# A change to a kernel

A Trainium2 kernel in Tile for eight cores. Each change is traced through the code before it is run; then its result is given, and at the end why.

## The inputs

From the reference program:

~~~python
kernel_name = 'mk_xattn_ffn_d1_seqx_r4_0a30d2'
~~~

The reference program's inputs, by name, type and shape, before any split over the cores:

~~~text
x: bfloat16 [128, 128, 256]
ctx_1024: bfloat16 [128, 128, 256]
L0_xattn_wq: bfloat16 [256, 256]
L0_xattn_wk: bfloat16 [256, 256]
L0_xattn_wv: bfloat16 [256, 256]
L0_xattn_wo: bfloat16 [256, 256]
L0_ffn_W_in: bfloat16 [256, 1024]
L0_ffn_b_in: bfloat16 [1024]
L0_ffn_W_out: bfloat16 [1024, 256]
L0_ffn_b_out: bfloat16 [256]
~~~

## The kernel

This version passes the check below.

~~~python
import math
import ml_dtypes
import numpy as np
from concourse import mybir, bass
from concourse.libnrt import PhysicalAddress, get_dma_mask_from_physical, logical_to_physical_core_id
from concourse.kernels.custom_comms.operand import DstId, remote_transfer
BF = mybir.dt.bfloat16
F32 = mybir.dt.float32
I16 = mybir.dt.int16
U16 = mybir.dt.uint16
A = mybir.AluOpType
AX = mybir.AxisListType
AF = mybir.ActivationFunctionType
ET = mybir.EngineType
ALL = ("core_a", "core_b", "hbm")
GROUPS = [list(range(8))]
NB = 16
NP = NB // 2
HQ_V = (0, 1, 2, 6, 10, 14)
CH = [(b, 1) for b in range(16)]
NCH = len(CH)
EPS = 1e-5
BL = [[2 * k, 2 * k + 1] for k in range(8)]
ON_V = (7,)
MM_V = (5, 6, 7)
SHIFT_G = ()
PERIOD = 3000
WINDOW = 6
ABS_S = 5
NORM_S = {g: 1 for g in range(7)}
W0 = 12000
SWAP = 1300
ARR = {"cst": 2550, "wk": 3300, "wq": 4070, "wv": 5820, "x0": 2320, "c0": 2950, "x1": 3700, "c1": 4850, "wf": 5450, "x2": 4450, "c2": 6620, "x3": 7000, "c3": 7400, "wo": 7800, "cst2": 6220}
ORDER = """
bnx_0 C_0 cen wka rs_0 cf_0 bnx_1 wqm fr_0 rs_1 K_0 bnx_2 wqa w1 C_1 k_0 X_0 fr_1 w2 xf_0 sw_0 wva C_2 cf_1 X_1
bnx_3 Q_0 cf_2 w3 K_1 ld4 q_0 wom C_3 xf_1 sa_0 K_2 k_1 Q_1 rs_2 sb_0 w4 sw_1 R0_0 R1_0 fr_2 q_1 top0_0 V_0 ld5
woa w5 C_4 bnx_4 v_0 X_2 xf_2 top1_0 cf_3 Q_2 k_2 im_0 rs_4 sa_1 K_3 q_2 sb_1 ld6 C_5 bnx_5 w5b R1_1 df_0 fr_4
w6 sw_2 R0_1 cf_5 V_1 sa_2 rs_5 ex_0 cf_4 top1_1 dm0 X_4 v_1 K_4 sm_0 rs_3 top0_1 k_3 ld7 K_5 xf_4 rc_0 dm1 fr_5
eq_0 sw_3 k_4 Q_4 sb_2 w7 fr_3 im_1 bnx_6 V_2 k_5 sw_4 df_1 q_4 R0_2 wt_0 eq_1 X_5 ex_1 R1_2 v_2 top0_2 X_3 ld8
xf_5 bnx_7 xf_3 sw_5 Q_5 mm_0 Q_3 sm_1 sa_4 q_5 sb_4 dm2 q_3 rs_7 rc_1 sa_5 T_0 R1_4 top1_2 mt_0 R0_4 rs_6 V_4
sb_5 Z_0 sa_3 v_4 C_6 df_2 sb_3 R1_5 fr_6 zf_0 R0_5 top1_4 V_3 cf_6 wt_1 O_0 im_2 ex_2 top0_5 v_3 R0_3 top0_4
x2_0 dm3 K_6 mm_1 im_4 bn2_0 X_6 k_6 V_5 xf_6 df_4 R1_3 eq_4 sw_6 fr_7 T_1 v_5 sm_2 top1_5 Q_6 rs2_0 mt_1 rc_2
q_6 eq_2 Z_1 df_5 top1_3 C_7 ex_4 wt_2 zf_1 dm4 X_7 cf_7 nm2_0 sm_4 O_1 sa_6 xf_7 rc_4 top0_3 K_7 ex_5 n21_0
wt_4 sb_6 Q_7 x2_1 n20_0 R0_6 k_7 im_3 im_5 sm_5 V_6 eq_3 ab_0 top0_6 sw_7 N_0 mm_4 q_7 R1_6 eq_5 dm5 xT_0
top1_6 v_6 df_3 T_4 mm_2 ex_3 sa_7 mt_4 sm_3 rc_5 im_6 rc_3 sb_7 Z_4 df_6 wt_5 T_2 eq_6 ex_6 zf_4 R1_7 sm_6
bn2_1 V_7 mt_2 O_4 v_7 rc_6 top1_7 rs2_1 R0_7 x2_4 Z_2 mm_5 dm6 top0_7 zf_2 wt_6 T_5 mt_5 O_2 df_7 im_7 nm2_1
n20_1 ex_7 n21_1 bn2_4 Z_5 ab_1 wt_3 N_1 mm_6 zf_5 sm_7 am_1 xT_1 T_6 rc_7 O_5 eq_7 mt_6 wt_7 mm_3 x2_2 dm7 Z_6
x2_5 zf_6 mm_7 rs2_4 T_3 bn2_5 T_7 mt_3 O_6 w8 mt_7 nm2_4 n20_4 rs2_5 bn2_2 Z_3 n21_4 Z_7 x2_6 N_4 n20_5 rs2_2
zf_3 nm2_5 bn2_6 n21_5 O_3 zf_7 nm2_2 am_5 rs2_6 N_5 n21_2 O_7 n20_2 x2_3 n20_6 xT_4 spin bn2_3 x2_7 ab_2 nm2_6
N_2 bn2_7 rs2_3 ab_4 n21_6 am_2 rs2_7 nm2_3 n20_3 xT_2 N_6 am_6 n21_3 n21_7 ab_3 n20_7 N_3 am_7 xT_6 N_7 xT_3
am_3 am_4 xT_7 ae_4 xT_5
""".split()
class Plan:
    HOP = {"E": 200, "S": 165, "V": 165, "G": 165, "D": 165}
    def __init__(self, banks):
        self.ops, self.banks = {}, banks
    def op(self, key, eng, dur, fn, deps=(), at=0, bank=None, g=0, due=None, lat=0):
        self.ops[key] = dict(eng=eng, dur=dur, fn=fn, deps=list(deps), at=at, bank=bank, g=g, due=due, lat=lat)
    def run(self):
        assert sorted(ORDER) == sorted(self.ops)
        free, end, plan = {}, {}, []
        bank_free, holder = [0.0] * self.banks, {}
        for k in ORDER:
            o = self.ops[k]
            t = max([o["at"], free.get(o["eng"], 0)] + [end[q] + (0 if self.ops[q]["eng"] == o["eng"] else self.HOP[self.ops[q]["eng"]]) for q in o["deps"]])
            b = None
            if o["bank"]:
                t = max(t, min(bank_free))
                b = max((j for j in range(self.banks) if bank_free[j] <= t), key=lambda j: bank_free[j])
                bank_free[b] = math.inf
                holder[o["bank"]] = b
            free[o["eng"]] = t + o["dur"]
            end[k] = t + o["dur"] + o["lat"]
            if k in holder:
                bank_free[holder.pop(k)] = end[k] + self.HOP[o["eng"]]
            plan.append((t, k, b))
        return plan, max(end.values())
    def emit(self):
        for _, k, b in self.run()[0]:
            o = self.ops[k]
            o["fn"](b) if o["bank"] else o["fn"]()
def input_shard_spec():
    return {
        "x": (ALL, None, None),
        "ctx_1024": (ALL, None, None),
        "L0_ffn_W_in": (None, ALL),
        "L0_ffn_W_out": (ALL, None),
    }
def _constants():
    t = np.arange(128.0)
    basis = np.zeros((128, 128))
    inv = np.zeros((128, 128))
    g1 = np.zeros((128, 128))
    g2 = np.zeros((128, 128))
    for w in range(64):
        a = (1 if w == 0 else 2) / 128
        c, s = np.cos(2 * np.pi * w * t / 128), np.sin(2 * np.pi * w * t / 128)
        basis[:, w] = c
        inv[:, w] = a * c
        g1[w] = a * c
        if w == 0:
            alt = np.cos(np.pi * t)
            basis[:, 64] = alt
            inv[:, 64] = alt / 128
            g1[64] = alt / 128
        else:
            basis[:, 64 + w] = s
            inv[:, 64 + w] = a * s
            g1[64 + w] = a * c
            g2[w] = -a * s
            g2[64 + w] = a * s
    p = np.arange(128)
    shift = (p[:, None] // 8 - np.arange(16)[None, :]) % 16
    mask = (np.arange(128)[None, :] // 16) == (p[:, None] % 8)
    return np.concatenate([basis, np.eye(128), g1, g2, inv, mask, shift], 1).astype(np.float32)
def kernel(tc, ins, outs):
    nc = tc.nc
    x, ctx, out = ins["x"], ins["ctx_1024"], outs[0]
    wq, wk, wv, wo = (ins["L0_xattn_w" + k] for k in "qkvo")
    w_in, b_in, w_out, b_out = (ins["L0_ffn_" + k] for k in ("W_in", "b_in", "W_out", "b_out"))
    V, S, G, T = nc.vector, nc.scalar, nc.gpsimd, nc.tensor
    cst = _constants()
    NC = cst.shape[1]
    table = nc.inline_tensor(cst.astype(ml_dtypes.bfloat16), name="xattn_tables")
    with tc.sbuf_pool(name="keep", bufs=1) as keep:
        cc_t = keep.tile([128, NC], BF, name="cst")
        xin = [keep.tile([128, 4, 256], BF, name=f"xin{g}") for g in range(4)]
        cin = [keep.tile([128, 4, 256], BF, name=f"cin{g}") for g in range(4)]
        x2 = [keep.tile([128, 2, 256], BF, name=f"x2_{k}") for k in range(NP)]
        xT = [keep.tile([128, 2, 512], BF, name=f"xT{g}") for g in range(4)]
        bo = keep.tile([128, 256], BF, name="bo")
        bi_b = keep.tile([128, 8], BF, name="bi_b")
        bi = keep.tile([128, 8], F32, name="bi")
        wmine = keep.tile([128, 514], BF, name="wmine")
        wall = keep.tile([128, 8, 514], BF, name="wall")
        ama = [keep.tile([128, 8, len(BL) + 1 - ABS_S if k == 0 else 1], F32, name=f"ama{k}") for k in range(2)]
        amx = [keep.tile([128, 1, len(BL) + 1 - ABS_S if k == 0 else 1], F32, name=f"amx{k}") for k in range(2)]
        ones_b = keep.tile([128, 128], BF, name="ones_b")
        sc1 = keep.tile([128, 8], F32, name="sc1")
        ostage = [keep.tile([128, n, 256], BF, name=f"ost{c}") for c, (_, n) in enumerate(CH)]
        every = [keep.tile([128, 7, n, 256], BF, name=f"every{c}") for c, (_, n) in enumerate(CH)]
        fbas = cc_t[:, 0:128]
        ident = cc_t[:, 128:256]
        g12 = [cc_t[:, 256:384], cc_t[:, 384:512]]
        ginv = cc_t[:, 512:640]
        mask = cc_t[:, 640:768].rearrange("p (h j) -> p h j", h=8)
        shift = cc_t[:, 768:784]
        wqr, wkr, wvr, wor = (keep.tile([128, 2, 256], BF, name=f"w{k}r") for k in "qkvo")
        wir = keep.tile([128, 2, 128], BF, name="wir")
        wur = keep.tile([128, 256], BF, name="wur")
        def load(eng, t, src, g, lo=0, hi=4):
            eng.dma_start(out=t[g][:, lo:hi], in_=src[4 * g + lo:4 * g + hi].rearrange("b t d -> t b d"))
        wsrc = lambda w_: w_.rearrange("(c p) n -> p c n", p=128)
        first = keep.tile([128, 2], F32, name="first")
        V.memset(first[:, 0:1], 0.0)
        S.activation(out=first[:, 1:2], in_=first[:, 0:1], func=AF.Exp)
        load(nc.sync, xin, x, 0, 0, 2)
        nc.sync.dma_start(out=cc_t[:, 0:256], in_=table[:, 0:256])
        load(nc.sync, cin, ctx, 0, 0, 2)
        nc.sync.dma_start(out=wkr[:], in_=wsrc(wk))
        load(nc.sync, xin, x, 0, 2, 4)
        nc.sync.dma_start(out=wqr[:], in_=wsrc(wq))
        load(nc.sync, xin, x, 1, 0, 2)
        load(nc.sync, cin, ctx, 0, 2, 4)
        nc.sync.dma_start(out=wir[:], in_=wsrc(w_in))
        nc.sync.dma_start(out=wur[:], in_=w_out[:, :])
        nc.sync.dma_start(out=wvr[:], in_=wsrc(wv))
        nc.sync.dma_start(out=cc_t[:, 256:], in_=table[:, 256:])
        load(nc.sync, cin, ctx, 1, 0, 2)
        load(nc.sync, xin, x, 1, 2, 4)
        load(nc.sync, cin, ctx, 1, 2, 4)
        nc.sync.dma_start(out=wor[:], in_=wsrc(wo))
        def late_load(k):
            if k < NP:
                load(nc.sync, xin, x, k // 2, k % 2 * 2, k % 2 * 2 + 2)
                load(nc.sync, cin, ctx, k // 2, k % 2 * 2, k % 2 * 2 + 2)
            else:
                nc.sync.dma_start(out=bo[:], in_=b_out[:].unsqueeze(0).to_broadcast([128, 256]))
                with nc.allow_non_contiguous_dma(reason="a small bias"):
                    nc.sync.dma_start(out=bi_b[:], in_=b_in.rearrange("(c p) -> p c", p=128))
        wqp, wkp = (keep.tile([128, 2, 256], BF, name=f"w{k}p") for k in "qk")
        wvp = keep.tile([128, 2, 256], BF, name="wvp")
        wof = keep.tile([128, 2, 256], BF, name="wof")
        V.memset(ones_b[:], 1.0)
        with tc.collective(replica_groups=GROUPS, shared_outs=[wall[:], ama[0][:], ama[1][:]] + [e[:] for e in every], sems=3 + NCH) as cc:
            def send(k, dst, src, pat):
                D["inc", k] = cc.remote_dma_broadcast_einops(dst, src, remote_sem=cc.sems[k], repeat=pat)
            def spread(k, dst, src, pat):
                inc = cc.remote_dma_broadcast_einops(dst, src, remote_sem=cc.sems[k], repeat=pat)
                cc.wait_inc(cc.sems[k], inc, acquire=[dst])
            anch = keep.tile([128, 64], BF, name="anch")
            def global_max(k, psum, tag, pd):
                ps = psum.tile([128, 129], F32, name=f"gp{k}", tag=tag, bufs=1)
                V.memset(ps[:, 128:129], 1e-8)
                V.memset(anch[:], 1.0)
                for _ in range(14):
                    T.matmul(pd[:, 0:64], lhsT=ones_b[:], rhs=anch[:], start=True, stop=True)
                spread(1 + k, ama[k][:], amx[k][:, 0, :], "R p c -> S p R c")
                m = keep.tile([128, 1], F32, name=f"gm{k}")
                V.tensor_reduce(out=m[:], in_=ama[k][:], axis=AX.XY, op=A.max)
                d = keep.tile([128, 128], BF, name=f"gd{k}")
                V.tensor_scalar(out=d[:], in0=ident, scalar1=m[:], scalar2=None, op0=A.mult)
                T.matmul(ps[:, 0:128], lhsT=ones_b[:], rhs=d[:], start=True, stop=True)
                a = keep.tile([128, 1], F32, name=f"ga{k}")
                V.tensor_reduce(out=a[:], in_=ps[:], axis=AX.X, op=A.max)
                r = keep.tile([128, 1], F32, name=f"gr{k}")
                V.reciprocal(out=r[:], in_=a[:])
                return a, r
            def to_int(out, in_, r):
                V.tensor_scalar(out=out, in0=in_, scalar1=r[:], scalar2=32767.0, op0=A.mult, op1=A.mult)
            def clip_int(out, in_):
                V.tensor_scalar(out=out, in0=in_, scalar1=-32768.0, scalar2=32767.0, op0=A.max, op1=A.min)
            with tc.psum_pool(name="pa", bufs=1) as pp, tc.sbuf_pool(name="work", bufs=4) as wk_pool:
                tl = wk_pool.tile
                mhalf = keep.tile([128, 4], F32, name="mhalf")
                noff = keep.tile([128, 128], BF, name="noff")
                cen = keep.tile([128, 128], BF, name="cen")
                mone = keep.tile([128, 2], F32, name="mone")
                G.memset(mhalf[:], -0.5)
                G.memset(mone[:], -1.0)
                G.memset(noff[:], -1.0 / 256)
                pd = pp.tile([128, 512], F32, name="pdum", tag="dum", bufs=1)
                def spin(n_, rhs, ps):
                    w_ = rhs.shape[-1]
                    for _ in range(n_):
                        T.matmul(ps[:, 0:w_], lhsT=ones_b[:], rhs=rhs, start=True, stop=True)
                spin(26, ones_b[:], pd)
                xs = lambda b: xin[b // 4][:, b % 4, :]
                cs = lambda b: cin[b // 4][:, b % 4, :]
                x2s = lambda b: x2[b // 2][:, b % 2, :]
                D = {}
                top_abs = keep.tile([128, 2, 256], BF, name="top_abs")
                P = Plan(7)
                pt_ = lambda shape, dt, name, bank: pp.tile(shape, dt, name=name, tag=f"b{bank}", bufs=1)
                def centre():
                    V.tensor_scalar(out=cen[:], in0=ident, scalar1=1.0 / 256, scalar2=None, op0=A.subtract)
                def wq_mm(bank):
                    pw = D["wq"] = pt_([128, 2, 256], F32, "pwq", bank)
                    for c in range(2):
                        for e in range(2):
                            T.matmul(pw[:, c, :], lhsT=cen[:] if c == e else noff[:], rhs=wqr[:, e, :], start=e == 0, stop=e == 1)
                def permute(eng, dst, src, c, h2, hd):
                    pat = "p (hp h2 dh) -> p h2 dh hp" if hd == "dh hp" else "p (hp h2 dh) -> p h2 hp dh"
                    s_ = src[:, c, :].rearrange(pat, h2=2, dh=16)[:, h2]
                    d_ = dst[:, c, h2 * 128:h2 * 128 + 128]
                    d_ = d_.rearrange("p (dh hp) -> p dh hp", hp=8) if hd == "dh hp" else d_.rearrange("p (hp dh) -> p hp dh", hp=8)
                    eng(out=d_, in_=s_)
                def perm_all(eng, dst, src, hd):
                    for c in range(2):
                        for h2 in range(2):
                            permute(eng, dst, src() if callable(src) else src, c, h2, hd)
                def wof_mm(bank):
                    pw = D["wof"] = pt_([128, 2, 256], F32, "pw", bank)
                    for h2 in range(2):
                        T.matmul(pw[:, h2, :], lhsT=ginv, rhs=wor[:, h2, :], start=True, stop=True)
                P.op("cen", "V", 150, centre, at=ARR["cst"], due=1800)
                P.op("wqm", "E", 524, wq_mm, ["cen"], at=ARR["wq"], bank="wqa", due=2000)
                P.op("wqa", "S", 632, lambda: perm_all(S.copy, wqp, D["wq"], "dh hp"), ["wqm"], due=2100)
                P.op("wka", "V", 540, lambda: perm_all(V.tensor_copy, wkp, wkr, "dh hp"), at=ARR["wk"], due=2200)
                P.op("wva", "G", 920, lambda: perm_all(G.tensor_copy, wvp, wvr, "hp dh"), at=ARR["wv"], due=3500)
                P.op("wom", "E", 262, wof_mm, at=ARR["wo"], bank="woa", due=12000)
                P.op("woa", "S", 478, lambda: S.copy(out=wof[:], in_=D["wof"][:]), ["wom"], due=12500)
                wa, wam, ws = (keep.tile([128, 2], F32, name=n_) for n_ in ("wa", "wam", "ws"))
                wi16 = keep.tile([128, 2, 256], I16, name="wi16")
                wsi = keep.tile([128, 1], F32, name="wsi")
                wib = keep.tile([128, 2, 256], BF, name="wib")
                def w_t(bank):
                    pt = D["pt"] = pt_([128, 2, 128], BF, "pt", bank)
                    for c in range(2):
                        T.transpose(pt[:, c, :], wir[:, c, :], ident)
                def w_max():
                    V.tensor_reduce(out=wam[:, 0:1], in_=D["pt"][:], axis=AX.XY, op=A.max, apply_absolute_value=True)
                    V.tensor_reduce(out=wam[:, 1:2], in_=wur[:], axis=AX.X, op=A.max, apply_absolute_value=True)
                def w_scale():
                    G.tensor_scalar(out=wa[:], in0=wam[:], scalar1=1e-8, scalar2=None, op0=A.max)
                    G.tensor_tensor(out=ws[:], in0=wa[:], in1=mone[:], op=A.pow)
                    G.tensor_scalar(out=ws[:], in0=ws[:], scalar1=127.0, scalar2=None, op0=A.mult)
                    G.tensor_scalar(out=wsi[:], in0=wa[:, 1:2], scalar1=1.0 / 127, scalar2=None, op0=A.mult)
                def w_int():
                    S.activation(out=wi16[:, 0, :], in_=D["pt"][:].rearrange("p c d -> p (c d)"), func=AF.Copy, scale=ws[:, 0:1])
                    S.activation(out=wi16[:, 1, :], in_=wur[:], func=AF.Copy, scale=ws[:, 1:2])
                def w_fin():
                    G.tensor_scalar(out=wib[:], in0=wi16[:], scalar1=-128.0, scalar2=127.0, op0=A.max, op1=A.min)
                def w_out():
                    S.activation(out=wmine[:, 256:512], in_=wib[:, 1, :], func=AF.Copy, scale=wsi[:])
                    S.copy(out=wmine[:, 512:514], in_=wam[:])
                def w_t2(bank):
                    pt = D["pt2"] = pt_([128, 2, 128], BF, "pt2", bank)
                    for c in range(2):
                        T.transpose(pt[:, c, :], wib[:, 0, c * 128:c * 128 + 128], ident)
                for k in range(4, NP + 1):
                    P.op(f"ld{k}", "D", 800, lambda k=k: late_load(k), ["ld%d" % (k - 1)] if k > 4 else [], lat=1700, at=6500 if k == 4 else 0, due=6500 + 2500 * (k - 4))
                P.op("w1", "E", 131, w_t, at=ARR["wf"], bank="w4", due=W0)
                P.op("w2", "V", 670, w_max, ["w1"], due=W0 + 500)
                P.op("w3", "G", 1500, w_scale, ["w2"], due=W0 + 500)
                P.op("w4", "S", 800, w_int, ["w3"], due=W0 + 1000)
                P.op("w5", "G", 1880, w_fin, ["w4"], due=W0 + 1500)
                P.op("w5b", "S", 495, w_out, ["w5"], due=W0 + 1500)
                P.op("w6", "E", 131, w_t2, ["w5"], bank="w7", due=W0 + 1500)
                P.op("w7", "S", 270, lambda: S.copy(out=wmine[:, 0:256], in_=D["pt2"][:].rearrange("p c f -> p (c f)")), ["w6"], due=W0 + 2000)
                P.op("w8", "G", 100, lambda: send(0, wall[:], wmine[:], "R p c -> S p R c"), ["w7", "w5b", f"wt_{len(BL) - 1}"], due=W0 + 2500)
                def stats(st, n, src):
                    mv = tl([128, n, 2], F32, name="mv" + st, tag="mv" + st, bufs=8)
                    s6 = tl([128, n, 6], F32, name="st" + st, tag="st" + st)
                    for i in range(n):
                        V.bn_stats(out=s6[:, i, :], in_=src(i))
                    for i in range(n):
                        V.bn_aggr(out=mv[:, i, :], in_=s6[:, i, :])
                    return mv
                def rstd(st, n, mv):
                    r = tl([128, n], F32, name="r" + st, tag="r" + st, bufs=8)
                    G.tensor_scalar(out=r[:], in0=mv[:, :, 1], scalar1=EPS, scalar2=None, op0=A.add)
                    G.tensor_tensor(out=r[:], in0=r[:], in1=mhalf[:, :n], op=A.pow)
                    return r
                def group(g, bl):
                    n = len(bl)
                    d = {}
                    k_ = lambda s_, *i: "_".join([s_, str(g)] + [str(j) for j in i])
                    def op(key, eng, dur, fn, deps=(), **kw):
                        P.op(k_(key), eng, dur, fn, [k_(q) if q[0] != "!" else q[1:] for q in deps], g=g, **kw)
                    def bnx():
                        d["mv"] = stats("a", n, lambda i: xs(bl[i]))
                    def rs():
                        d["r"] = rstd("a", n, d["mv"])
                    def fr():
                        f = d["f"] = tl([128, n, 128], BF, name="f", bufs=6)
                        if g == 0:
                            for i in range(n):
                                V.tensor_scalar(out=f[:, i, :], in0=fbas, scalar1=d["r"][:, i:i + 1], scalar2=None, op0=A.mult)
                        else:
                            G.tensor_tensor(out=f[:], in0=fbas.unsqueeze(1).to_broadcast([128, n, 128]), in1=d["r"][:].unsqueeze(2).to_broadcast([128, n, 128]), op=A.mult)
                    def x_mm(bank):
                        p = d["pX"] = pt_([128, n, 2, 128], F32, "pX", bank)
                        for i, b in enumerate(bl):
                            for c in range(2):
                                T.matmul(p[:, i, c, :], lhsT=xs(b)[:, c * 128:c * 128 + 128], rhs=d["f"][:, i, :], start=True, stop=True)
                    def c_mm(bank):
                        p = d["pC"] = pt_([128, n, 2, 128], F32, "pC", bank)
                        for i, b in enumerate(bl):
                            for c in range(2):
                                T.matmul(p[:, i, c, :], lhsT=cs(b)[:, c * 128:c * 128 + 128], rhs=fbas, start=True, stop=True)
                    def evac(dst, src, shape):
                        def f():
                            t = d[dst] = tl(shape, BF, name=dst, bufs=dict(v=6, cf=6, k=6, q=5).get(dst, 4))
                            S.copy(out=t[:], in_=d[src][:])
                        return f
                    def k_mm(bank):
                        p = d["pK"] = pt_([128, n, 256], F32, "pK", bank)
                        for i in range(n):
                            for c in range(2):
                                T.matmul(p[:, i, :], lhsT=d["cf"][:, i, c, :], rhs=wkp[:, c, :], start=c == 0, stop=c == 1)
                    def q_mm(bank):
                        p = d["pQ"] = pt_([128, n, 256], F32, "pQ", bank)
                        for i in range(n):
                            for c in range(2):
                                T.matmul(p[:, i, :], lhsT=d["xf"][:, i, c, :], rhs=wqp[:, c, :], start=c == 0, stop=c == 1)
                    def swap():
                        d["ks"] = tl([128, n, 256], BF, name="ks", bufs=5)
                        nc.sync.dma_start(out=d["ks"][0:64], in_=d["k"][64:128])
                        nc.sync.dma_start(out=d["ks"][64:128], in_=d["k"][0:64])
                    def v_mm(bank):
                        p = d["pV"] = pt_([128, 2, n, 128], F32, "pV", bank)
                        for h2 in range(2):
                            for c in range(2):
                                T.matmul(p[:, h2, :, :], lhsT=wvp[:, c, h2 * 128:h2 * 128 + 128], rhs=d["cf"][:, :, c, :], start=c == 0, stop=c == 1)
                    def prod(a):
                        def f():
                            if a == 0:
                                d["sp"] = tl([128, 2, n, 256], BF, name="sp")
                            V.tensor_tensor(out=d["sp"][:, a, :, :], in0=d["q"][:], in1=d["k" if a == 0 else "ks"][:], op=A.mult)
                        return f
                    def corr(i):
                        def f(bank):
                            p = d["pR", i] = pt_([128, 2, 128], F32, "pR", bank)
                            for h2 in range(2):
                                for a in range(2):
                                    T.matmul(p[:, h2, :], lhsT=d["sp"][:, a, i, h2 * 128:h2 * 128 + 128], rhs=g12[a], start=a == 0, stop=a == 1)
                        return f
                    def top(i):
                        def f():
                            if "mx" not in d:
                                d["mx"] = tl([128, 2 * n, 8], F32, name="mx")
                                d["ix"] = tl([128, 2 * n, 8], U16, name="ix")
                            for h2 in range(2):
                                V.max(out=d["mx"][:, 2 * i + h2, :], in_=d["pR", i][:, h2, :])
                            for h2 in range(2):
                                V.max_index(out=d["ix"][:, 2 * i + h2, :], in_max=d["mx"][:, 2 * i + h2, :], in_values=d["pR", i][:, h2, :])
                        return f
                    m = 2 * n
                    E, ed = (V, "V") if g in ON_V else (G, "G")
                    def diff():
                        t = d["df"] = tl([128, m, 4], F32, name="df")
                        E.tensor_tensor(out=t[:], in0=d["mx"][:, :, 0:4], in1=d["mx"][:, :, 0:1].to_broadcast([128, m, 4]), op=A.subtract)
                    def low4():
                        im = d["im"] = tl([128, m, 4], U16, name="im")
                        V.tensor_scalar(out=im[:], in0=d["ix"][:, :, 0:4], scalar1=15, scalar2=None, op0=A.bitwise_and)
                    def onehot():
                        im = d["im"]
                        t = d["eq"] = tl([128, 4 * m, 16], BF, name="eq")
                        V.tensor_tensor(out=t[:], in0=im[:].rearrange("p a i -> p (a i)").unsqueeze(2).to_broadcast([128, 4 * m, 16]),
                                        in1=shift.unsqueeze(1).to_broadcast([128, 4 * m, 16]), op=A.is_equal)
                    def expo():
                        t = d["ex"] = tl([128, m, 4], F32, name="ex")
                        S.activation(out=t[:], in_=d["df"][:], func=AF.Exp)
                    def total():
                        d["sm"] = tl([128, m], F32, name="sm")
                        V.tensor_reduce(out=d["sm"][:], in_=d["ex"][:], axis=AX.X, op=A.add)
                    def recip():
                        rc = d["rc"] = tl([128, m, 1], F32, name="rc")
                        V.reciprocal(out=rc[:, :, 0], in_=d["sm"][:])
                    def weigh():
                        wt = tl([128, m, 4], F32, name="wt")
                        E.tensor_tensor(out=wt[:], in0=d["ex"][:], in1=d["rc"][:].to_broadcast([128, m, 4]), op=A.mult)
                        ew = tl([128, m, 4, 16], F32, name="ew", bufs=2)
                        E.tensor_tensor(out=ew[:].rearrange("p a i j -> p (a i) j"), in0=d["eq"][:], in1=wt[:].rearrange("p a i -> p (a i)").unsqueeze(2).to_broadcast([128, 4 * m, 16]), op=A.mult)
                        e2 = tl([128, m, 2, 16], F32, name="e2", bufs=2)
                        E.tensor_tensor(out=e2[:], in0=ew[:, :, 0:2, :], in1=ew[:, :, 2:4, :], op=A.add)
                        ck = d["ck"] = tl([128, m, 16], BF, name="ck")
                        E.tensor_tensor(out=ck[:], in0=e2[:, :, 0, :], in1=e2[:, :, 1, :], op=A.add)
                    def widen():
                        t = d["mm"] = tl([128, m, 8, 16], BF, name="mm")
                        (V if g in MM_V else G).tensor_tensor(out=t[:], in0=d["ck"][:].unsqueeze(2).to_broadcast([128, m, 8, 16]), in1=mask.unsqueeze(1).to_broadcast([128, m, 8, 16]), op=A.mult)
                    def t_mm(bank):
                        p = d["pT"] = pt_([128, m, 128], BF, "pT", bank)
                        for a in range(m):
                            T.transpose(p[:, a, :], d["mm"][:, a].rearrange("p h j -> p (h j)"), ident)
                    def z_mm(bank):
                        p = d["pZ"] = pt_([128, m, 128], F32, "pZ", bank)
                        for a in range(m):
                            T.matmul(p[:, a, :], lhsT=d["v"][:, a % 2, a // 2, :], rhs=d["mt"][:, a, :], start=True, stop=True)
                    def o_mm(bank):
                        p = d["pO"] = pt_([128, n, 256], F32, "pO", bank)
                        for i, b in enumerate(bl):
                            T.matmul(p[:, i, :], lhsT=ident, rhs=xs(b), start=True, stop=False)
                            for h2 in range(2):
                                T.matmul(p[:, i, :], lhsT=d["zf"][:, 2 * i + h2, :], rhs=wof[:, h2, :], start=False, stop=h2 == 1)
                    def x2_ev():
                        o = x2[bl[0] // 2][:, bl[0] % 2:bl[0] % 2 + n, :]
                        S.copy(out=o, in_=d["pO"][:])
                    def bn2():
                        d["mv2"] = stats("b", n, lambda i: x2s(bl[i]))
                    def rs2():
                        r = d["r2"] = rstd("b", n, d["mv2"])
                    def shift2():
                        t = d["nm2"] = tl([128, n], F32, name="nm2")
                        if g in SHIFT_G:
                            G.tensor_tensor(out=t[:], in0=d["mv2"][:, :, 0], in1=d["r2"][:], op=A.mult)
                            G.tensor_scalar(out=t[:], in0=t[:], scalar1=-1.0, scalar2=None, op0=A.mult)
                        else:
                            V.scalar_tensor_tensor(out=t[:], in0=d["mv2"][:, :, 0], scalar=-1.0, in1=d["r2"][:], op0=A.mult, op1=A.mult)
                    def norm2(i, eng):
                        def f():
                            if "xn" not in d:
                                d["xn"] = tl([128, n, 256], BF, name="xn")
                            if eng == "V":
                                V.tensor_scalar(out=d["xn"][:, i, :], in0=x2s(bl[i]), scalar1=d["mv2"][:, i, 0:1], scalar2=d["r2"][:, i:i + 1], op0=A.subtract, op1=A.mult)
                            else:
                                S.activation(out=d["xn"][:, i, :], in_=x2s(bl[i]), func=AF.Identity, bias=d["nm2"][:, i:i + 1], scale=d["r2"][:, i:i + 1])
                        return f
                    def absv():
                        t = d["ab"] = top_abs if g == 0 else tl([128, n, 256], BF, name="ab", bufs=2)
                        S.activation(out=t[:], in_=d["xn"][:], func=AF.Abs)
                    def amax_run():
                        V.tensor_tensor(out=top_abs[:], in0=top_abs[:], in1=d["ab"][:], op=A.max)
                    def amax_end():
                        V.tensor_tensor(out=top_abs[:, 0, :], in0=top_abs[:, 0, :], in1=top_abs[:, 1, :], op=A.max)
                        V.tensor_reduce(out=amx[0][:, 0, 0:1], in_=top_abs[:, 0, :], axis=AX.X, op=A.max)
                    def amax():
                        V.tensor_reduce(out=amx[0][:, 0, g - ABS_S + 1:g - ABS_S + 2], in_=d["xn"][:], axis=AX.XY, op=A.max, apply_absolute_value=True)
                    def n_mm(bank):
                        p = d["pN"] = pt_([128, 2, n, 128], BF, "pN", bank)
                        for i in range(n):
                            for c in range(2):
                                T.transpose(p[:, c, i, :], d["xn"][:, i, c * 128:c * 128 + 128], ident)
                    def n_ev():
                        b0 = bl[0] % 4
                        S.copy(out=xT[bl[0] // 4][:, :, b0 * 128:(b0 + n) * 128].rearrange("p c (b t) -> p c b t", b=n), in_=d["pN"][:])
                    ev = 60 + 209 * n
                    bn = 872 if n == 2 else 537
                    pe = 0.512
                    op("bnx", "V", bn, bnx, ["!ld%d" % (bl[0] // 2)] if bl[0] > 6 else [], at=ARR.get(f"x{bl[0] // 2}", 0))
                    op("rs", "G", 782 if n == 1 else 941, rs, ["bnx"])
                    op("fr", "V" if g == 0 else "G", 326 if g == 0 else 667 if n == 2 else 453, fr, ["rs"])
                    room = [f"!Z_{g - WINDOW}"] if g >= WINDOW else []
                    op("X", "E", 256 * n * pe, x_mm, ["fr"] + room, bank=k_("xf"))
                    op("xf", "S", ev, evac("xf", "pX", [128, n, 2, 128]), ["X"])
                    op("C", "E", 256 * n * pe, c_mm, room + (["!ld%d" % (bl[0] // 2)] if bl[0] > 6 else []), at=ARR.get(f"c{bl[0] // 2}", 0), bank=k_("cf"))
                    op("cf", "S", ev, evac("cf", "pC", [128, n, 2, 128]), ["C"])
                    op("K", "E", 512 * n * pe, k_mm, ["cf", "!wka"], bank=k_("k"))
                    op("k", "S", ev, evac("k", "pK", [128, n, 256]), ["K"])
                    op("sw", "D", 1100, swap, ["k"], lat=SWAP)
                    op("Q", "E", 512 * n * pe, q_mm, ["xf", "!wqa"], bank=k_("q"))
                    op("q", "S", ev, evac("q", "pQ", [128, n, 256]), ["Q"])
                    op("sa", "V", 70 + 133 * n, prod(0), ["q", "k"])
                    op("sb", "V", 70 + 133 * n, prod(1), ["sa", "sw"])
                    for i in range(n):
                        op(f"R{i}", "E", 512 * pe, corr(i), ["sb"], bank=k_(f"top{i}"))
                        op(f"top{i}", "V", 800, top(i), [f"R{i}"])
                    op("V", "E", 512 * n * pe, v_mm, ["cf", "sb", "!wva"], bank=k_("v"))
                    op("v", "S", ev, evac("v", "pV", [128, 2, n, 128]), ["V"])
                    tops = [f"top{i}" for i in range(n)]
                    op("df", ed, 90 if ed == "V" else 180, diff, tops)
                    op("im", "V", 73, low4, tops, lat=127)
                    op("eq", "V", 65 + 137 * n, onehot, ["im"])
                    op("ex", "S", 107, expo, ["df"])
                    op("sm", "V", 85, total, ["ex"], lat=127)
                    op("rc", "V", 94, recip, ["sm"])
                    op("wt", ed, 1240 if ed == "V" else 560 + 590 * n, weigh, ["rc", "eq"])
                    op("mm", "V" if g in MM_V else "G", (168 if g in MM_V else 553) * n, widen, ["wt"])
                    op("T", "E", 256 * n * pe, t_mm, ["mm"], bank=k_("mt"))
                    op("mt", "S", ev, evac("mt", "pT", [128, m, 128]), ["T"])
                    op("Z", "E", 256 * n * pe, z_mm, ["mt", "v"], bank=k_("zf"))
                    op("zf", "S", ev, evac("zf", "pZ", [128, m, 128]), ["Z"])
                    op("O", "E", 768 * n * pe, o_mm, ["zf", "!woa"], bank=k_("x2"))
                    op("x2", "S", ev, x2_ev, ["O"])
                    op("bn2", "V", bn, bn2, ["x2"])
                    op("rs2", "G", 782 if n == 1 else 941, rs2, ["bn2"])
                    on_s = NORM_S.get(g, 0)
                    if on_s:
                        op("nm2", "G" if g in SHIFT_G else "V", 350 if g in SHIFT_G else 71, shift2, ["rs2"])
                    for i in range(n):
                        e_ = "S" if i >= n - on_s else "V"
                        op(f"n2{i}", e_, 256 if e_ == "V" else 493, norm2(i, e_), ["rs2"] + (["nm2"] if e_ == "S" else []))
                    n2s = [f"n2{i}" for i in range(n)]
                    if g < ABS_S:
                        op("ab", "S", ev, absv, n2s)
                        if g:
                            op("am", "V", 335, amax_run, ["ab"] + (["!am_%d" % (g - 1)] if g > 1 else ["!ab_0"]))
                        if g == ABS_S - 1:
                            op("ae", "V", 700, amax_end, ["am"])
                    else:
                        op("am", "V", 60 + 270 * n, amax, n2s)
                    op("N", "E", 256 * n * pe, n_mm, n2s, bank=k_("xT"))
                    op("xT", "S", ev, n_ev, ["N"])
                for g, bl in enumerate(BL):
                    group(g, bl)
                for j in range(8):
                    P.op(f"dm{j}", "E", 262, lambda: spin(4, ones_b[:], pd), at=12000 + 4000 * j, due=14000 + 4000 * j)
                P.op("spin", "E", 1050, lambda: spin(4, cc_t[:, 0:512], pd), [f"O_{len(BL) - 1}"], due=200000)
                w1 = wall[:, :, 0:256].rearrange("p r (c f) -> p r c f", c=2)
                w2 = wall[:, :, 256:512]
                cw = keep.tile([128, 8], F32, name="cw")
                with tc.manual_schedule(engines={ET.PE, ET.Activation, ET.DVE, ET.Pool, ET.SP}):
                    P.emit()
                    early = keep.tile([128, 1], F32, name="early")
                    S.activation(out=early[:], in_=mhalf[:, 0:1], func=AF.Gelu)
                    spin(8, cc_t[:, 0:512], pd)
                    cc.wait_inc(cc.sems[0], D["inc", 0], acquire=[wall[:]])
                    V.tensor_scalar(out=cw[:], in0=wall[:, :, 512], scalar1=1e-8, scalar2=1.0 / (127.0 * 32767.0), op0=A.max, op1=A.mult)
                    V.tensor_copy(out=bi[:], in_=bi_b[:])
                    a1, s1 = global_max(0, pp, "b0", pd)
                    spin(4, cc_t[:, 0:512], pd)
                    s1s = keep.tile([128, 1], F32, name="s1s")
                    xi = [keep.tile([128, 2, 512], I16, name=f"xi{g}") for g in range(4)]
                    xq = [keep.tile([128, 2, 512], BF, name=f"xq{g}") for g in range(4)]
                    both = slice(0, 2)
                    ti = lambda g, c: to_int(xi[g][:, c], xT[g][:, c], s1)
                    ci = lambda g, c: clip_int(xq[g][:, c], xi[g][:, c])
                    ti(0, 0)
                    V.tensor_scalar(out=s1s[:], in0=s1[:], scalar1=32767.0, scalar2=None, op0=A.mult)
                    S.activation(out=xi[1][:, 1], in_=xT[1][:, 1], func=AF.Copy, scale=s1s[:])
                    S.activation(out=xi[2][:], in_=xT[2][:], func=AF.Copy, scale=s1s[:])
                    ti(0, 1)
                    ci(0, 0)
                    ci(0, 1)
                    ti(1, 0)
                    ci(1, 1)
                    ci(1, 0)
                    V.tensor_scalar(out=sc1[:], in0=cw[:], scalar1=a1[:], scalar2=None, op0=A.mult)
                    ti(3, both)
                    ci(2, both)
                    ci(3, both)
            with tc.sbuf_pool(name="ffn", bufs=1) as fp, tc.manual_schedule(engines={ET.PE, ET.Activation, ET.DVE, ET.Pool}):
                hid = fp.tile([128, 8, 2048], BF, name="hid")
                x2b = [fp.tile([128, 2, 256], BF, name=f"x2b_{k}") for k in range(NP)]
                with tc.psum_pool(name="ph", bufs=4) as ph:
                    dum = fp.tile([128, 2], BF, name="dum")
                    G.tensor_tensor(out=dum[:], in0=xq[3][:, 0, 0:2], in1=xq[3][:, 1, 0:2], op=A.add)
                    for k in range(NP):
                        G.tensor_tensor(out=x2b[k][:], in0=x2[k][:], in1=bo[:].unsqueeze(1).to_broadcast([128, 2, 256]), op=A.add)
                    run = fp.tile([128, 15], F32, name="run")
                    def part(t0):
                        return t0, ph.tile([128, 2, 512], F32, name="pH")
                    def mm(f, t, g, c, first):
                        T.matmul(t[1][:, g - t[0], :], lhsT=w1[:, f, c, :], rhs=xq[g][:, c, :], start=first, stop=not first)
                    def gelu(f, t, t0, t1, col):
                        h = hid[:, f, t0:t1]
                        o = t[0] * 512
                        S.activation(out=h, in_=t[1][:].rearrange("p g t -> p (g t)")[:, t0 - o:t1 - o], func=AF.Gelu, bias=bi[:, f:f + 1], scale=sc1[:, f:f + 1])
                        m_ = fp.tile([128, 2048], BF, name="mg", bufs=2)[:, :t1 - t0]
                        V.tensor_scalar(out=m_.bitcast(U16), in0=h.bitcast(U16), scalar1=0x7fff, scalar2=None, op0=A.bitwise_and)
                        V.tensor_scalar(out=m_, in0=m_, scalar1=run[:, col - 1:col] if col else 0.0, scalar2=None, op0=A.max, op1=A.max, accum_out=run[:, col:col + 1] if col < 15 else amx[1][:, 0, :])
                    order = [(0, 0), (1, 0), (0, 2), (1, 2)] + [(f, t0) for f in range(2, 8) for t0 in (0, 2)]
                    for col, (f, t0) in enumerate(order):
                        t = part(t0)
                        for g in range(t0, t0 + 2):
                            for c in range(2) if g != 1 else (1, 0):
                                mm(f, t, g, c, c == (g == 1))
                        gelu(f, t, t0 * 512, t0 * 512 + 1024, col)
                    spin(11, hid[:, 4, 0:512], part(0)[1][:, 0, :])
                with tc.psum_pool(name="po", bufs=1) as po:
                    pd = po.tile([128, 512], F32, name="pdum2")
                    spin(3, hid[:, 7, 1536:2048], pd)
                    a2, s2 = global_max(1, po, "s", pd)
                    spin(4, hid[:, 7, 1536:2048], pd)
                    inv2 = keep.tile([128, 1], F32, name="inv2")
                    s2s = keep.tile([128, 1], F32, name="s2s")
                    def finish_chunk(c):
                        b0, n = CH[c]
                        V.scalar_tensor_tensor(out=ostage[c][:], in0=D["pF", c][:, :n], scalar=inv2[:], in1=x2b[b0 // 2][:, b0 % 2:b0 % 2 + n], op0=A.mult, op1=A.add)
                    for ci, (b0, n) in enumerate(CH):
                        hi = fp.tile([128, 8, 256], I16, name="hi", bufs=2)
                        hq = fp.tile([128, 8, 256], BF, name="hq", bufs=3)
                        p = po.tile([128, 2, 256], F32, name="pF", bufs=4)
                        t0, t1 = b0 * 128, (b0 + n) * 128
                        for u0 in range(0, n * 128, 128):
                            b = b0 + u0 // 128
                            if b in HQ_V:
                                for h in (slice(0, 4), slice(4, 8)) if b == 0 else (slice(None),):
                                    to_int(hi[:, h, u0:u0 + 128], hid[:, h, b * 128:b * 128 + 128], s2)
                            else:
                                S.activation(out=hi[:, :, u0:u0 + 128], in_=hid[:, :, b * 128:b * 128 + 128], func=AF.Copy, scale=s2s[:])
                        if ci:
                            clip_int(hq[:, :, :n * 128], hi[:, :, :n * 128])
                        else:
                            for h in (slice(0, 4), slice(4, 8)):
                                clip_int(hq[:, h, :128], hi[:, h, :128])
                            V.tensor_scalar(out=s2s[:], in0=s2[:], scalar1=32767.0, scalar2=None, op0=A.mult)
                            V.tensor_scalar(out=inv2[:], in0=a2[:], scalar1=1.0 / 32767.0, scalar2=None, op0=A.mult)
                        for b in range(n):
                            for f in range(8):
                                T.matmul(p[:, b, :], lhsT=hq[:, f, b * 128:b * 128 + 128], rhs=w2[:, f, :], start=f == 0, stop=f == 7)
                        D["pF", ci] = p
                        if ci:
                            finish_chunk(ci - 1)
                    finish_chunk(len(CH) - 1)
            for arm in tc.SwitchCoreId([ET.Pool, ET.SP], n=512):
                rank = arm.logical % 8
                phys = lambda r: logical_to_physical_core_id(arm.logical - rank + r, arm.node_id_4 & 1, trn_type="TRN2")
                pd = phys(0)
                dpa = PhysicalAddress.from_phys(pd)
                if rank != 0:
                    m = get_dma_mask_from_physical(arm.pa.phys, pd)
                    for c in range(NCH):
                        cc.remote_dma_fused([remote_transfer(dst_ids=[DstId(rid=dpa.rid, pnc=dpa.pnc)], dma_engine_mask=m, remote_sem=cc.sems[3 + c].sem,
                                                             src=ostage[c][:], dst=every[c][:, rank - 1])])
                else:
                    tot = sum(bin(get_dma_mask_from_physical(phys(r), pd)).count("1") for r in range(1, 8))
                    for c in range(NCH):
                        cc.wait_inc(cc.sems[3 + c], tot, acquire=[every[c][:]])
                    by_rank = out.rearrange("(r q) t d -> t r q d", r=8)
                    def own(c):
                        b0, n = CH[c]
                        nc.sync.dma_start(out=out[b0:b0 + n].rearrange("b t d -> t b d"), in_=ostage[c][:])
                    own(0)
                    for c, (b0, n) in enumerate(CH):
                        if c + 1 < NCH:
                            own(c + 1)
                        if n == 1:
                            nc.sync.dma_start(out=by_rank[:, 1:, b0], in_=every[c][:, :, 0])
                        else:
                            for r in range(1, 8):
                                nc.sync.dma_start(out=by_rank[:, r, b0:b0 + n], in_=every[c][:, r - 1])
~~~

## The check

Each version is built for the chip and then run in the instruction-level simulator with its race detector on. The run must end, and the outputs must be finite and agree with the reference within bounds. A version can fail by a data race, a semaphore race, a deadlock, NaN or inf, wrong values, a read of memory that it has not written, or a refusal by the build. The simulator fills memory that was never written with NaN and refuses most reads of bytes that still belong to an earlier tile. Tile gives a tile its slot at its first write; tiles of one tag take their slots in the order in which the code first writes them, while other ready work may be reordered; a deadlock over slots is found when the kernel is built. The race detector takes semaphore waits and drains, with what follows from them, as order. Queue order serves between TensorE's matmuls and transposes, except in the row-tile case below; on another engine it does not order a compute instruction's write after an earlier compute instruction's read, whatever the distance. It also counts as data races, when nothing orders them, two engines on one PSUM bank and 32-partition quadrant, reads included; two matmuls from different row tiles of one tiling mode into one bank and quadrant; and two Pool instructions in which different Q7 cores both read or both write the same 16 partitions, the cores being counted from each operand's start partition. A wait on an engine's compute instruction covers its earlier compute instructions. Most reads of SBUF or PSUM bytes last written under another tensor's name are refused, padding included.

## Change 1, to the kernel above

~~~diff
--- before.py
+++ after.py
@@ -133,8 +133,8 @@
         bi = keep.tile([128, 8], F32, name="bi")
         wmine = keep.tile([128, 514], BF, name="wmine")
         wall = keep.tile([128, 8, 514], BF, name="wall")
-        ama = [keep.tile([128, 8, len(BL) + 1 - ABS_S if k == 0 else 1], F32, name=f"ama{k}") for k in range(2)]
-        amx = [keep.tile([128, 1, len(BL) + 1 - ABS_S if k == 0 else 1], F32, name=f"amx{k}") for k in range(2)]
+        ama = [keep.tile([128, 8, len(BL) + 1 - ABS_S if k == 0 else 6], F32, name=f"ama{k}") for k in range(2)]
+        amx = [keep.tile([128, 1, len(BL) + 1 - ABS_S if k == 0 else 6], F32, name=f"amx{k}") for k in range(2)]
         ones_b = keep.tile([128, 128], BF, name="ones_b")
         sc1 = keep.tile([128, 8], F32, name="sc1")
         ostage = [keep.tile([128, n, 256], BF, name=f"ost{c}") for c, (_, n) in enumerate(CH)]
@@ -578,7 +578,13 @@
                     G.tensor_tensor(out=dum[:], in0=xq[3][:, 0, 0:2], in1=xq[3][:, 1, 0:2], op=A.add)
                     for k in range(NP):
                         G.tensor_tensor(out=x2b[k][:], in0=x2[k][:], in1=bo[:].unsqueeze(1).to_broadcast([128, 2, 256]), op=A.add)
-                    run = fp.tile([128, 15], F32, name="run")
+                    run = fp.tile([128, 12], F32, name="run")
+                    def merge(c0, c1):
+                        while c1 - c0 > 1:
+                            h = (c1 - c0) // 2
+                            o = run[:, c0:c0 + h] if h > 1 else amx[1][:, 0, c0 // 8:c0 // 8 + 1]
+                            G.tensor_tensor(out=o, in0=run[:, c0:c0 + h], in1=run[:, c0 + h:c1], op=A.max)
+                            c1 = c0 + h
                     def part(t0):
                         return t0, ph.tile([128, 2, 512], F32, name="pH")
                     def mm(f, t, g, c, first):
@@ -589,7 +595,9 @@
                         S.activation(out=h, in_=t[1][:].rearrange("p g t -> p (g t)")[:, t0 - o:t1 - o], func=AF.Gelu, bias=bi[:, f:f + 1], scale=sc1[:, f:f + 1])
                         m_ = fp.tile([128, 2048], BF, name="mg", bufs=2)[:, :t1 - t0]
                         V.tensor_scalar(out=m_.bitcast(U16), in0=h.bitcast(U16), scalar1=0x7fff, scalar2=None, op0=A.bitwise_and)
-                        V.tensor_scalar(out=m_, in0=m_, scalar1=run[:, col - 1:col] if col else 0.0, scalar2=None, op0=A.max, op1=A.max, accum_out=run[:, col:col + 1] if col < 15 else amx[1][:, 0, :])
+                        V.tensor_scalar(out=m_, in0=m_, scalar1=0.0, scalar2=None, op0=A.max, op1=A.max, accum_out=run[:, col:col + 1] if col < 12 else amx[1][:, 0, col - 10:col - 9])
+                        if col in (7, 11):
+                            merge(col // 8 * 8, col + 1)
                     order = [(0, 0), (1, 0), (0, 2), (1, 2)] + [(f, t0) for f in range(2, 8) for t0 in (0, 2)]
                     for col, (f, t0) in enumerate(order):
                         t = part(t0)
~~~

### Trace

1. The hunks in order.
 - `ama[1]` goes from [128, 8, 1] to [128, 8, 6] and `amx[1]` from [128, 1, 1] to [128, 1, 6]. Both are F32 in `keep`.
 - `run` goes from 15 to 12 columns, and `merge(c0, c1)` is added. It issues Pool max operations on `run` and on `amx[1]` columns `c0 // 8`.
 - In `gelu`, `scalar1` becomes 0.0. `accum_out` goes to `run[:, col]` for col < 12, else to `amx[1][:, 0, col - 10:col - 9]`. `merge` runs at col 7 and col 11.
 - No PSUM bank, semaphore or tag is altered by name. The payload of `spread(1 + k, ...)` for k = 1 widens from 1 to 6 columns.

2. Space. The growth is small, but the total may be near the limit, so it is added with 32-byte padding.
 - `keep`: cst 1568; xin, cin, x2 and xT 32768; bo 512; bi_b and bi 64; wmine 1056; wall 8224; ama 128 + 192; amx 64; ones_b 256; sc1 32; ostage 8192; every 57344. Running sum 110400.
 - `keep`, continued: raw weights 4096 + 1024; first 32; permuted weights 4096; anch 128; the gm, gd, ga, gr set 704; mhalf, noff, cen, mone 576; top_abs 1024; wa to wib 2176; cw, early, s1s 96; xi and xq 16384; inv2 and s2s 64. Total 140800.
 - `work` beside it: statistics 1536; f 3072; xf 4096; cf 6144; k 6144; q 5120; v 6144; ks 5120; sp 8192; mx, ix, df, im 1152; eq 2048; ex, sm, rc, wt 768; ew, e2, ck 3584; mm, mt, zf 12288; nm2 128; xn 4096; ab 2048. Total 71680.
 - Sum 212480. The Trainium skill's SBUF page gives about 208 KiB usable, which leaves a few hundred bytes.
 - `ffn` replaces `work`: hid 32768, x2b 8192, dum 32, run 64, mg 8192, hi 8192, hq 12288 make 69728. With `keep` that is 210528.
 - The change adds 160 bytes, all in `ama[1]`: `amx[1]` and `run` stay within their padded sizes. Both phases fit by this sum, the first narrowly.

3. Does the column indexing cover all of `amx[1]`? `order` has 4 + 12 = 16 entries, so col runs from 0 to 15.
 - Cols 0 to 11 write `run[:, 0]` to `run[:, 11]`, inside 12 columns.
 - Col 12 writes `amx[1]` column 2, col 13 column 3, col 14 column 4 and col 15 column 5.
 - Columns 0 and 1 must come from `merge`.

4. `merge` by hand.
 - At col 7, `col // 8 * 8` is 0 and the call is `merge(0, 8)`. First trip: h = 4, `run[0:4] = max(run[0:4], run[4:8])`, c1 = 4. Second: h = 2, `run[0:2] = max(run[0:2], run[2:4])`, c1 = 2. Third: h = 1, the output is `amx[1][:, 0, 0:1]` from `run[0:1]` and `run[1:2]`, c1 = 1, and the loop ends.
 - At col 11 the call is `merge(8, 12)`. First trip: h = 2, `run[8:10] = max(run[8:10], run[10:12])`, c1 = 10. Second: h = 1, the output is `amx[1][:, 0, 1:2]`.
 - Every column of `run` read has been written by its accumulator output. With step 3, all six columns of `amx[1]` are written once, so no NaN reaches the broadcast.

5. Is the maximum still complete without the chain? Formerly each col took `run[:, col - 1]` as a floor and the last result went to `amx[1]`. Now each col yields its own maximum over a floor of 0.0, which is the form col 0 already had, and those values are absolute, hence not negative. Eight cols reduce to column 0, four to column 1, and four stay single. The reduction `V.tensor_reduce(out=m[:], in_=ama[k][:], axis=AX.XY, op=A.max)` spans all 8 × 6 values. A maximum of bf16 values held in F32 rounds nothing, so `a2` is unchanged. `m_` is read by nothing after its own accumulation, so the missing floor in its stored values has no reader.

6. Are the new operands legal? Pool reads and writes F32 in SBUF only: `run` is an `fp` tile and `amx[1]` a `keep` tile, so the rule that GpSimd cannot touch PSUM is not met. Shapes are [128, h] on all three operands, and [128, 1] in the last trip. The in-place output coincides exactly with `in0`, element for element, so no partial overlap reads changed data. Max is an ordinary ALU operation, already used on Pool in `w_scale` through `tensor_scalar`. The `accum_out` slices are [128, 1].

7. Pool after Vector: can `merge` read `run` before the accumulator has landed? `run` is a pool tile, and the surrounding `tc.manual_schedule` fixes the issue order while dependencies through tiles still draw waits. The existing ACT to Vector path through `hid` has no hand-written wait either. The read of `run[:, 7]` therefore waits for the Vector instruction, which covers the earlier ones. Vector's next writes go to `run[:, 8]` and up, bytes that Pool is not touching.

8. Pool against Pool: does trip 2 read what trip 1 wrote without order? The Trainium skill's GPSIMD page warns that consecutive Pool instructions are no barrier between Q7 cores when a different core's partitions are read. Here every operand starts at partition 0 and spans 128, so core k meets only partitions 16k to 16k+15, its own. The write into `run[0:2]` after trip 1's read of `run[0:4]` follows trip 1's own write of those bytes, and that tile dependency carries the wait.

9. Neighbours on Pool: `dum` and the eight `x2b` additions precede `merge`. They need `xq[3]`, `x2` and `bo`, all produced before the hidden loop, so `merge` cannot hold them in a cycle. Vector does not wait on `merge` before `global_max(1, ...)`, and `merge` waits only on Vector cols already issued. No circle forms.

10. The broadcast. `spread(2, ama[1][:], amx[1][:, 0, :], "R p c -> S p R c")` now has c = 6 on both sides, matching [128, 6] into [128, 8, 6]. The k = 0 call already carries c = 4 through the same pattern. The wait uses the increment that the call returns, so a changed transfer is counted consistently. `shared_outs` names `ama[1][:]` whole. The source has two writing engines, Vector for columns 2 to 5 and Pool for 0 and 1, and the read of the tile depends on both.

11. Weighing. The riskiest new access is the broadcast's read of `amx[1]` columns 0 and 1, written by Pool. It is closed by `o = run[:, c0:c0 + h] if h > 1 else amx[1][:, 0, c0 // 8:c0 // 8 + 1]` reaching both columns, with the tile dependency ordering them. The remaining doubt is the narrow space margin. The version is expected to build and give the same scales.

Verdict before the run: it passes the check (chance of passing: 88 in 100).

### Result

The version was refused by the build.

~~~text
AssertionError: tensor_tensor on nc.gpsimd: max with in0 dt.float32, in1 dt.float32 and out dt.float32 has no Pool-engine datapath: with a floating-point out the Pool engine runs only pow, or add, subtract and mult on floating-point inputs (neuron-cc: NCC_IBIR766 "the Pool engine only supports pow/add/subtract/mult for float TensorTensor", or NCC_IXCG966 / NCC_IXCG083 when in0 is a 32- or 64-bit integer); use nc.vector.tensor_tensor
~~~

## Trying a fix

The message refuses a max `tensor_tensor` on `nc.gpsimd` whose `in0`, `in1` and out are all float32: with a floating-point out that instruction offers only pow, add, subtract and mult on Pool. The change's `merge` issues exactly this, `G.tensor_tensor(out=o, in0=run[:, c0:c0 + h], in1=run[:, c0 + h:c1], op=A.max)`, on the F32 tile `run`. The call at col 7 is first, with h = 4. Step 6 took the `tensor_scalar` max of `w_scale` as precedent, but that is another instruction. A repair can supply a two-tensor max on an engine that has it. Vector has one, as `amax_run` shows, and the message names it. A Pool `tensor_scalar` takes one value per partition, so it does not fit h = 4 or 2. The other printed `G.tensor_tensor` calls use add, mult, subtract or pow.

~~~diff
--- before.py
+++ after.py
@@ -584,5 +584,5 @@
                             h = (c1 - c0) // 2
                             o = run[:, c0:c0 + h] if h > 1 else amx[1][:, 0, c0 // 8:c0 // 8 + 1]
-                            G.tensor_tensor(out=o, in0=run[:, c0:c0 + h], in1=run[:, c0 + h:c1], op=A.max)
+                            V.tensor_tensor(out=o, in0=run[:, c0:c0 + h], in1=run[:, c0 + h:c1], op=A.max)
                             c1 = c0 + h
                     def part(t0):
~~~

All five merge operations move to Vector, which has a float max of two tensors. `run` and `amx[1]` then have Vector as their only writer, and the tile dependencies still order each trip after the one before. Columns 0 to 5 are each written once. No tile is added. The refused build may have hidden the space total, 212480 bytes of about 208 KiB by step 2, or trouble with the six-column broadcast; both seem unlikely. Chance of passing: 92 in 100.

The patched version passed the check.

The run confirms that the build accepts Vector for all five merge operations and that the whole version, with the six-column broadcast, passes; it was not run on a chip. The patch cures the fault for the check and adds no extra wait by hand. It gives up only the placement of `merge` on Pool. The printed code shows no other place to mend.

## Why change 1 failed

The deciding rule is the one in the message: a Pool `tensor_tensor` with floating-point output has a fixed short list of operations, and max is not on it. Before the change no line met that rule with a max. The running maximum was carried by Vector, through `scalar1=run[:, col - 1:col] if col else 0.0` and `accum_out`, and the two-tensor maxima, as in `amax_run`, were on `V` too.

On a chip. The build refuses this version, so no program exists and nothing reaches a chip.

The trace in hindsight. Step 6 went wrong: "Max is an ordinary ALU operation, already used on Pool in `w_scale` through `tensor_scalar`." It carried legality from one instruction to another. The two-tensor line of `w_scale` itself uses `A.pow`. Listing every Pool `tensor_tensor` of the kernel before the change, those issued through `E` included, would have shown that max had no precedent. That is a warning; the prohibition itself is the engine rule.

Steps 3 and 4, the column count and the halving, hold, and the patched version relies on them. Step 9's claim that Vector does not wait on `merge` before `global_max(1, ...)` concerned the Pool form, which was never built; in the patched version the merges are Vector's own work. The same goes for the two writing engines of step 10. Step 11 put the remaining doubt on the narrow space margin. The patched version leaves every tile size of the change as it was and was built, so space was not the fault; the expectation that the version builds fell with step 6.

To carry over. When a change puts a new operation on a Pool `tensor_tensor` with float operands, check that exact instruction, operation and dtype: the message allows only pow, add, subtract and mult for a float output. A Pool `tensor_scalar` with the same operation is no precedent.
